# First full version of a one-core graph aggregation plus top-1 expert FFN kernel in raw Bass with hand-placed semaphores

A Trainium2 kernel in raw Bass, reviewed for correctness before it was run.

## The reference

~~~python
import numpy as np
import jax
import jax.numpy as jnp
def _softmax(x, axis=-1):
    return jax.nn.softmax(x, axis=axis)
def _gelu(x):
    return jax.nn.gelu(x, approximate=True)
def _silu(x):
    return jax.nn.silu(x)
def _sigmoid(x):
    return jax.nn.sigmoid(x)
def _layernorm(x, axis=-1, eps=1e-05):
    m = jnp.mean(x, axis=axis, keepdims=True)
    v = jnp.var(x, axis=axis, keepdims=True)
    return (x - m) / jnp.sqrt(v + eps)
def _scatter_add(tgt, idx, src, axis=0):
    return tgt.at[idx].add(src)
def _segment_sum(src, seg, n):
    return jax.ops.segment_sum(src, seg, n)
kernel_name = 'mk_gnn_ffn_d1_gnn_r8_890b99'
def setup_inputs(seed: int=0):
    np.random.seed(seed)
    _w = jnp.asarray
    def _rec_inputs():
        import jax
        import jax.numpy as jnp
        _gk = jax.random.key(seed)
        x = -7.329e-05 + 0.9999 * jax.random.normal(jax.random.fold_in(_gk, 1), (12500, 256), jnp.float32)
        src = jax.random.randint(jax.random.fold_in(_gk, 2), (200000,), 0, 12500, jnp.int32)
        dst = jnp.minimum((12500 * jax.random.uniform(jax.random.fold_in(_gk, 3), (200000,)) ** 2.0).astype(jnp.int32), 99999)
        _o = jnp.argsort(dst, stable=True)
        src = src[_o]
        dst = dst[_o]
        return (x, src, dst)
    x, src, dst = _rec_inputs()
    def _L0_gnn_setup():
        import jax, jax.numpy as jnp
        import numpy as np
        N = 25000
        E = 75000
        C = 256
        key = jax.random.key(seed)
        k1, k2, k3, k4, k5 = jax.random.split(key, 5)
        x = jax.random.normal(k1, (N, C), dtype=jnp.float32)
        sources = jax.random.randint(k2, (E,), 0, N, dtype=jnp.int64)
        targets = jax.random.randint(k3, (E,), 0, N, dtype=jnp.int64)
        norm = jax.random.uniform(k4, (N, 1), dtype=jnp.float32)
        std = float(np.sqrt(2.0 / (C + C)))
        weight = jax.random.normal(k5, (C, C), dtype=jnp.float32) * std
        return {'x': x, 'sources': sources, 'targets': targets, 'norm': norm, 'weight': weight}
    _L0_gnn_all = _L0_gnn_setup()
    _L0_gnn_in = {k: v for k, v in _L0_gnn_all.items() if k in ('weight',)}
    del _L0_gnn_all
    def _L0_ffn_setup():
        import jax, jax.numpy as jnp
        import numpy as np
        C = 256
        HID = 1024
        E = 8
        TEMP = 1.0
        key = jax.random.key(seed)
        ks = jax.random.split(key, 7)
        x = jax.random.normal(ks[0], (8, 2048, C), dtype=jnp.float32)
        W1 = jax.random.normal(ks[1], (C, HID), dtype=jnp.float32) * 0.02
        b1 = jnp.zeros((HID,), dtype=jnp.float32)
        Wg = jax.random.normal(ks[2], (HID, E), dtype=jnp.float32) * 0.02
        bg = jnp.zeros((E,), dtype=jnp.float32)
        Wd = jax.random.normal(ks[3], (E, HID, C), dtype=jnp.float32) * 0.02
        bd = jnp.zeros((E, C), dtype=jnp.float32)
        return {'x': x, 'W1': W1, 'b1': b1, 'Wg': Wg, 'bg': bg, 'Wd': Wd, 'bd': bd}
    _L0_ffn_all = _L0_ffn_setup()
    _L0_ffn_in = {k: v for k, v in _L0_ffn_all.items() if k in ('W1', 'b1', 'Wg', 'bg', 'Wd', 'bd')}
    del _L0_ffn_all
    return {'x': x, 'src': src, 'dst': dst, 'L0_gnn_weight': _L0_gnn_in['weight'], 'L0_ffn_W1': _L0_ffn_in['W1'], 'L0_ffn_b1': _L0_ffn_in['b1'], 'L0_ffn_Wg': _L0_ffn_in['Wg'], 'L0_ffn_bg': _L0_ffn_in['bg'], 'L0_ffn_Wd': _L0_ffn_in['Wd'], 'L0_ffn_bd': _L0_ffn_in['bd']}
def reference(x, src, dst, L0_gnn_weight, L0_ffn_W1, L0_ffn_b1, L0_ffn_Wg, L0_ffn_bg, L0_ffn_Wd, L0_ffn_bd):
    import jax
    import jax.numpy as jnp
    def _L0_gnn_ref(x, sources, targets, norm, weight):
        import jax, jax.numpy as jnp
        import numpy as np
        N = 25000
        E = 75000
        C = 256
        agg = x.at[targets].add(x[sources])
        h = norm * agg
        return h @ weight
    def _L0_ffn_ref(x, W1, b1, Wg, bg, Wd, bd):
        import jax, jax.numpy as jnp
        import numpy as np
        C = 256
        HID = 1024
        E = 8
        TEMP = 1.0
        orig_shape = x.shape
        xf = x.reshape(-1, orig_shape[-1])
        H = jax.nn.gelu(xf @ W1 + b1, approximate=False)
        probs = jax.nn.softmax((H @ Wg + bg) / TEMP, axis=-1)
        assign = jnp.argmax(probs, axis=-1)
        out = jnp.zeros_like(xf)
        for e in range(Wd.shape[0]):
            y = H @ Wd[e] + bd[e]
            sel = (assign == e)[:, None]
            out = out + jnp.where(sel, probs[:, e:e + 1] * y, 0.0)
        return out.reshape(orig_shape)
    deg = jnp.maximum(jax.ops.segment_sum(jnp.ones(dst.shape, jnp.float32), dst, num_segments=12500), 1.0)
    deg_isqrt = deg ** (-0.5)
    x = x + _L0_gnn_ref(_layernorm(x, axis=-1), src, dst, deg_isqrt[:, None], L0_gnn_weight)
    x = x + _L0_ffn_ref(_layernorm(x, axis=-1)[None], L0_ffn_W1, L0_ffn_b1, L0_ffn_Wg, L0_ffn_bg, L0_ffn_Wd, L0_ffn_bd)[0]
    return x
_drawn_inputs = setup_inputs
def setup_inputs(seed=0):
    import zlib
    import numpy as np
    out = dict(_drawn_inputs(seed))
    spreads = {'L0_ffn_b1': (0.0, 0.8), 'L0_ffn_bg': (0.0, 0.571), 'L0_ffn_bd': (0.0, 0.8)}
    factors = {'L0_ffn_W1': 3.841, 'L0_ffn_Wg': 4.103, 'L0_ffn_Wd': 4.712}
    for name, (base, spread) in spreads.items():
        noise = np.random.default_rng([zlib.crc32(name.encode()), seed]).standard_normal(out[name].shape)
        drawn = base * np.exp(spread * noise) if base else spread * noise
        out[name] = jnp.asarray(drawn.astype(out[name].dtype))
    for name, factor in factors.items():
        out[name] = (out[name] * factor).astype(out[name].dtype)
    return out
~~~

## The kernel

A first version; none has passed the check yet.

The kernel keeps the layer-normalised node rows in SBUF. It gathers neighbour rows from a DRAM table and sums them per destination tile with one-hot matmuls, where an extra column of ones yields the degree. It then applies the GNN weight and residual, normalises again, picks one expert per row and scatters the rows into per-expert regions of DRAM. Each expert's rows are run in blocks of 256, and the results are gathered back, scaled by the top probability and added to the residual. Five engine programs run side by side, ordered only by semaphores, with software rings for gathers, PSUM banks and output tiles.

~~~python
import concourse.bass as bass
from concourse import mybir
from contextlib import ExitStack
def gnn_moe_program(nc, x, src, dst, w_gnn, w1, b1, wg, bg, wd, bd, out):
    F32, I32, U32 = mybir.dt.float32, mybir.dt.int32, mybir.dt.uint32
    ALU = mybir.AluOpType
    ACT = mybir.ActivationFunctionType
    AX = mybir.AxisListType
    P = 128
    N, C = x.shape
    E = src.shape[0]
    HID = w1.shape[1]
    NE = wg.shape[1]
    EPS = 1e-5
    KC = C // P
    KH = HID // P
    NT = -(-N // P)
    LAST = N - (NT - 1) * P
    NPAD = NT * P
    LN_GROUPS = 7
    LT = NT // LN_GROUPS
    assert NT % LN_GROUPS == 0 and NT % 2 == 0
    U = 4
    RING = 4
    NB = -(-E // (U * P * RING)) * RING
    NCH = NB * U
    AGG_ITERS = NB // RING
    CROWS = -(-NCH // P)
    BROWS = -(-NB // P)
    PAD_DST = NPAD - 1
    assert N <= PAD_DST
    AW = C + 1
    BT = 2 * P
    SUPER = NT // 2
    CAP = NPAD + BT
    QMAX = (NPAD // BT + NE + 1) // 2 * 2
    G5 = 7
    N5 = NT // (2 * G5)
    assert NT == N5 * 2 * G5
    ctx = ExitStack()
    with ctx:
        def sb(name, shape, dt=F32):
            return ctx.enter_context(nc.sbuf_tensor(name, shape, dt))
        def pb(name):
            return ctx.enter_context(nc.psum_tensor(name, [P, 512], F32))
        def sem(name):
            return ctx.enter_context(nc.semaphore(name))
        table = nc.dram_tensor("xn_table", (NPAD, C), F32).ap()
        ranges_d = nc.dram_tensor("tile_ranges", (2 * BROWS, P), I32).ap()
        routed = nc.dram_tensor("routed_rows", (NE * CAP + 2 * BT, C), F32).ap()
        agg = sb("agg", [P, NT, AW])
        dst_t = sb("dst_t", [P, NCH])
        src_t = sb("src_t", [P, NCH], I32)
        gath = sb("gath", [P, RING * U, 260])
        onehot = sb("onehot", [P, RING * U, P])
        idx_ring = sb("idx_ring", [P, RING * U], U32)
        ranges = sb("ranges", [1, 2 * BROWS * P], I32)
        iota = sb("iota", [P, P])
        ident = sb("ident", [P, P])
        before = sb("before", [P, P])
        ones = sb("ones", [P, P])
        tile_base = sb("tile_base", [P, NT])
        iota8 = sb("iota8", [P, NE])
        w_sb = sb("w_sb", [P, KC, C])
        w1_sb = sb("w1_sb", [P, KC, HID])
        b1_sb = sb("b1_sb", [P, KH])
        wg_sb = sb("wg_sb", [P, KH, NE])
        bg_sb = sb("bg_sb", [NE, 1])
        wd_sb = sb("wd_sb", [P, 2, KH, C])
        bd_sb = sb("bd_sb", [P, 2, C])
        hid = sb("hid", [P, KH, BT])
        rows_t = sb("rows_t", [P, KC, BT])
        rows = sb("rows", [P, 2, C])
        agg_t = sb("agg_t", [P, KC, BT])
        xraw = sb("xraw", [P, 2, C])
        yrow = sb("yrow", [P, 2, C])
        zrow = sb("zrow", [P, 2, C])
        stats = sb("stats", [P, LT, 6])
        mv = sb("mv", [P, LT, 2])
        rstd = sb("rstd", [P, NT])
        norm = sb("norm", [P, NT])
        deg = sb("deg", [P, NT])
        nr_a = sb("nr_a", [P, NT])
        nr_b = sb("nr_b", [P, NT])
        nr_i = sb("nr_i", [P, NT], I32)
        logit_t = sb("logit_t", [NE, BT])
        logit = sb("logit", [P, 2, NE])
        max8 = sb("max8", [P, 2, 8])
        arg8 = sb("arg8", [P, 2, 8], U32)
        argf = sb("argf", [P, 2])
        pick = sb("pick", [P, 2, NE])
        place = sb("place", [P, 2, NE])
        base = sb("base", [P, NE])
        posf = sb("posf", [P, 2])
        pos_now = sb("pos_now", [P, 2], U32)
        pos_all = sb("pos_all", [P, NT], U32)
        below_max = sb("below_max", [P, NT, NE])
        prob = sb("prob", [P, NT])
        pos_ring = sb("pos_ring", [P, 2 * G5], U32)
        cnt = sb("cnt", [1, NE])
        cnt_i = sb("cnt_i", [1, NE], I32)
        cum = sb("cum", [1, NE + 2])
        zero_at = sb("zero_at", [1, NE], I32)
        q_iota = sb("q_iota", [1, QMAX])
        q_e = sb("q_e", [1, QMAX])
        q_row = sb("q_row", [1, QMAX])
        q_lo = sb("q_lo", [1, QMAX])
        q_hi = sb("q_hi", [1, QMAX])
        q_tab = sb("q_tab", [1, 2, QMAX], I32)
        q_n = sb("q_n", [1, 1], I32)
        spare = gath[:, :, :].rearrange("p a b -> p (a b)")
        dst_i = spare[:, 0:CROWS * P].bitcast(I32)
        src_i = spare[:, CROWS * P:2 * CROWS * P].bitcast(I32)
        spare2 = onehot[:, :, :].rearrange("p a b -> p (a b)")
        blk_i = spare2.bitcast(I32)
        dst_f = wd_sb[:, :, :, :].rearrange("p a b c -> p (a b c)")[:, 0:CROWS * P]
        src_f = wd_sb[:, :, :, :].rearrange("p a b c -> p (a b c)")[:, CROWS * P:2 * CROWS * P]
        blk_lo = nr_i[:, 0:BROWS]
        blk_hi = nr_i[:, BROWS:2 * BROWS]
        blk_f = nr_a[:, 0:2 * BROWS]
        range_f = rows[0:2 * BROWS, 0, 0:P]
        range_i = rows[0:2 * BROWS, 1, 0:P].bitcast(I32)
        ps_agg = [pb(f"ps_agg{r}") for r in range(RING)]
        ps_t = pb("ps_t")
        ps_m = pb("ps_m")
        ps_h = [pb(f"ps_h{i}") for i in range(2)]
        ps_gate, ps_small = ps_agg[0], ps_agg[1]
        names = """pads_set edges_in weights_in const_base consts_ready edges_float tr_done tr_copied
        blk_ready blk_tr blk_rows range_out range_in normed table_written
        idx_ready gather_turn onehot_ready sums_done sums_added sums_final
        agg_ready xraw0_in xraw1_in aggt_done aggt_copied gnn_done x1_done rows_ready rowst_done rowst_copied
        hid_done gelu_done gate_done gate_copied gatet_done pick_ready place_done pos_ready
        scat_done zero_ready tail_zeroed plan_ready blk_in wd_in0 wd_in1
        y_done y_ready y_stored prob_ready pos_put exp_done t_turn out_done0 out_done1 out_ready zeros_in spare_zeroed""".split()
        s = {n: sem(n) for n in names}
        x_in = [sem(f"x_in{g}") for g in range(LN_GROUPS)]
        gathered = [sem(f"gathered{r}") for r in range(RING)]
        visit_done = [sem(f"visit_done{r}") for r in range(RING)]
        y_in = [sem(f"y_in{i}") for i in range(2 * G5)]
        block = ctx.enter_context(nc.Block())
        def edge_rows(a):
            def pieces(w, ncol):
                full = E // (P * w)
                yield (slice(0, P), slice(0, full), a[0:full * P * w].rearrange("(j p q) -> p j q", p=P, q=w))
                rest = E - full * P * w
                n = rest // w
                yield (slice(0, n), full, a[full * P * w:full * P * w + n * w].rearrange("(p q) -> p q", q=w))
                if rest % w:
                    yield (slice(n, n + 1), full, a[E - rest % w:E].rearrange("(p q) -> p q", p=1))
            return pieces
        def load_edges(eng, a, buf, w):
            n = 0
            for p, j, part in edge_rows(a)(w, None):
                d = buf[p, j, 0:part.shape[-1]]
                eng.dma_start(d, part).then_inc(s["edges_in"], 16)
                n += 16
            return n
        CH_PIECES = 3 if (E % (P * P)) % P else 2
        BL_PIECES = 3 if (E % (P * U * P)) % (U * P) else 2
        @block.sync
        def _(sp):
            sp.wait_ge(s["pads_set"], 1)
            for g in range(LN_GROUPS):
                t0, t1 = g * LT, (g + 1) * LT
                full = t1 if t1 < NT else NT - 1
                sp.dma_start(agg[:, t0:full, 0:C],
                             x[t0 * P:full * P, :].rearrange("(t p) c -> p t c", p=P)).then_inc(x_in[g], 16)
                if full < t1:
                    sp.dma_start(agg[0:LAST, NT - 1, 0:C], x[(NT - 1) * P:N, :]).then_inc(x_in[g], 16)
                if g == 0:
                    load_edges(sp, dst, dst_i.rearrange("p (j q) -> p j q", q=P), P)
                    load_edges(sp, src, src_i.rearrange("p (j q) -> p j q", q=P), P)
                    load_edges(sp, dst, blk_i.rearrange("p (j q) -> p j q", q=U * P), U * P)
            sp.dma_start(w_sb[:, :, :], w_gnn.rearrange("(k p) c -> p k c", p=P)).then_inc(s["weights_in"], 16)
            sp.dma_start(w1_sb[:, :, :], w1.rearrange("(k p) c -> p k c", p=P)).then_inc(s["weights_in"], 16)
            sp.dma_start(wg_sb[:, :, :], wg.rearrange("(k p) c -> p k c", p=P)).then_inc(s["weights_in"], 16)
            with nc.allow_non_contiguous_dma(reason="a few bias values"):
                sp.dma_start(b1_sb[:, :], b1.rearrange("(k p) -> p k", p=P)).then_inc(s["weights_in"], 16)
                sp.dma_start(bg_sb[:, :], bg.rearrange("(p q) -> p q", q=1)).then_inc(s["weights_in"], 16)
            sp.wait_ge(s["blk_rows"], 1)
            sp.dma_start(ranges_d, range_i).then_inc(s["range_out"], 16)
            sp.wait_ge(s["range_out"], 16)
            sp.dma_start(ranges[0:1, :], ranges_d.rearrange("(o a) q -> o (a q)", o=1)).then_inc(s["range_in"], 16)
            for g in range(LN_GROUPS):
                sp.wait_ge(s["normed"], g + 1)
                sp.dma_start(table[g * LT * P:(g + 1) * LT * P, :].rearrange("(t p) c -> p t c", p=P),
                             agg[:, g * LT:(g + 1) * LT, 0:C]).then_inc(s["table_written"], 16)
            sp.wait_ge(s["zero_ready"], 1)
            sp.dma_start(routed[NE * CAP:NE * CAP + 2 * BT, :].rearrange("(a p k) c -> p a (k c)", a=2, p=P),
                         zrow[:, :, :].rearrange("p k c -> p (k c)").unsqueeze(1).to_broadcast([P, 2, 2 * C])
                         ).then_inc(s["spare_zeroed"], 16)
            with sp.Fori(0, SUPER - 1) as i:
                sp.wait_ge(s["x1_done"], i)
                sp.dma_start(xraw[:, 0, :], x[bass.ds(i * BT, P), :]).then_inc(s["xraw0_in"], 16)
                sp.dma_start(xraw[:, 1, :], x[bass.ds(i * BT + P, P), :]).then_inc(s["xraw1_in"], 16)
            sp.wait_ge(s["x1_done"], SUPER - 1)
            sp.dma_start(xraw[:, 0, :], x[(NT - 2) * P:(NT - 1) * P, :]).then_inc(s["xraw0_in"], 16)
            sp.dma_start(xraw[0:LAST, 1, :], x[(NT - 1) * P:N, :]).then_inc(s["xraw1_in"], 16)
            sp.wait_ge(s["plan_ready"], 1)
            for e in range(NE):
                at = sp.value_load(zero_at[0:1, e:e + 1], min_val=0, max_val=NE * CAP)
                sp.dma_start(routed[bass.ds(at, BT), :].rearrange("(p k) c -> p k c", p=P),
                             zrow[:, :, :]).then_inc(s["tail_zeroed"], 16)
            sp.wait_ge(s["tail_zeroed"], NE * 16)
            sp.wait_ge(s["scat_done"], SUPER * 32)
            sp.wait_ge(s["spare_zeroed"], 16)
            steps = sp.value_load(q_n[0:1, 0:1], min_val=1, max_val=QMAX // 2)
            with sp.Fori(0, steps) as i:
                for h in range(2):
                    e = sp.value_load(q_tab[0:1, 0, bass.ds(2 * i + h, 1)], min_val=0, max_val=NE - 1)
                    row = sp.value_load(q_tab[0:1, 1, bass.ds(2 * i + h, 1)], min_val=0, max_val=NE * CAP + BT)
                    sp.wait_ge(s["y_ready"], 2 * i + h)
                    sp.dma_start(rows[:, :, :], routed[bass.ds(row, BT), :].rearrange("(p k) c -> p k c", p=P)
                                 ).then_inc(s["blk_in"], 16)
                    sp.dma_start(wd_sb[:, h, :, :],
                                 wd[bass.ds(e, 1), :, :].rearrange("o (k p) c -> p (o k) c", p=P)
                                 ).then_inc(s[f"wd_in{h}"], 16)
                    sp.dma_start(bd_sb[:, h, :], bd[bass.ds(e, 1), :].to_broadcast([P, C])).then_inc(s[f"wd_in{h}"], 16)
                    sp.wait_ge(s["y_ready"], 2 * i + h + 1)
                    sp.dma_start(routed[bass.ds(row, BT), :].rearrange("(p k) c -> p k c", p=P),
                                 yrow[:, :, :]).then_inc(s["y_stored"], 16)
                    sp.wait_ge(s["y_stored"], 32 * i + 16 * h + 16)
            sp.sem_inc(s["blk_ready"], 1)
            with sp.Fori(0, N5 - 1) as i:
                for h in range(2):
                    sp.wait_ge(s["out_ready"], 2 * i + h + 1)
                    sp.dma_start(out[bass.ds((2 * i + h) * (G5 * P), G5 * P), :].rearrange("(t p) c -> p t c", p=P),
                                 gath[:, h * G5:(h + 1) * G5, 0:C]).then_inc(s[f"out_done{h}"], 16)
            sp.wait_ge(s["out_ready"], 2 * N5 - 1)
            t0 = (2 * N5 - 2) * G5
            sp.dma_start(out[t0 * P:(t0 + G5) * P, :].rearrange("(t p) c -> p t c", p=P),
                         gath[:, 0:G5, 0:C]).then_inc(s["out_done0"], 16)
            t0 += G5
            sp.wait_ge(s["out_ready"], 2 * N5)
            sp.dma_start(out[t0 * P:(NT - 1) * P, :].rearrange("(t p) c -> p t c", p=P),
                         gath[:, G5:2 * G5 - 1, 0:C]).then_inc(s["out_done1"], 16)
            sp.dma_start(out[(NT - 1) * P:N, :], gath[0:LAST, 2 * G5 - 1, 0:C]).then_inc(s["out_done1"], 16)
            sp.wait_ge(s["out_done0"], 16 * N5)
            sp.wait_ge(s["out_done1"], 16 * (N5 + 1))
        @block.gpsimd
        def _(pool):
            pool.memset(ident[:, :], 0.0).then_inc(s["const_base"], 1)
            pool.memset(before[:, :], 1.0).then_inc(s["const_base"], 1)
            pool.iota(iota[:, :], pattern=[[1, P]], base=0, channel_multiplier=0,
                      allow_small_or_imprecise_dtypes=True).then_inc(s["consts_ready"], 1)
            pool.iota(tile_base[:, :], pattern=[[P, NT]], base=0, channel_multiplier=0,
                      allow_small_or_imprecise_dtypes=True).then_inc(s["consts_ready"], 1)
            pool.iota(iota8[:, :], pattern=[[1, NE]], base=0, channel_multiplier=0,
                      allow_small_or_imprecise_dtypes=True).then_inc(s["consts_ready"], 1)
            pool.iota(base[:, :], pattern=[[CAP, NE]], base=0, channel_multiplier=0,
                      allow_small_or_imprecise_dtypes=True).then_inc(s["consts_ready"], 1)
            pool.iota(q_iota[:, :], pattern=[[1, QMAX]], base=0, channel_multiplier=0,
                      allow_small_or_imprecise_dtypes=True).then_inc(s["consts_ready"], 1)
            pool.wait_ge(s["const_base"], 2)
            pool.affine_select(out=ident[:, :], in_=ident[:, :], compare_op=ALU.not_equal, fill=1.0, base=0,
                               pattern=[[-1, P]], channel_multiplier=1).then_inc(s["consts_ready"], 1)
            pool.affine_select(out=before[:, :], in_=before[:, :], compare_op=ALU.is_gt, fill=0.0, base=0,
                               pattern=[[1, P]], channel_multiplier=-1).then_inc(s["consts_ready"], 1)
            pool.wait_ge(s["table_written"], 16 * LN_GROUPS)
            with pool.Fori(0, AGG_ITERS) as i:
                for r in range(RING):
                    pool.wait_ge(s["sums_done"], RING * i + r + 1)
                    pool.wait_ge(s["idx_ready"], RING * i + r + 1)
                    pool.sem_inc(s["gather_turn"], 1)
                    for u in range(U):
                        k = r * U + u
                        pool.indirect_dma_start(
                            gath[:, k, 0:C], None, table,
                            bass.IndirectOffsetOnAxis(ap=idx_ring[:, k:k + 1], axis=0)).then_inc(gathered[r], 16)
            with pool.Fori(0, SUPER) as i:
                pool.wait_ge(s["pos_ready"], i + 1)
                pool.sem_inc(s["gather_turn"], 1)
                for a in range(2):
                    pool.indirect_dma_start(
                        routed, bass.IndirectOffsetOnAxis(ap=pos_now[:, a:a + 1], axis=0),
                        rows[:, a, :], None).then_inc(s["scat_done"], 16)
            pool.wait_ge(s["blk_ready"], 1)
            with pool.Fori(0, N5) as i:
                for h in range(2):
                    pool.wait_ge(s["pos_put"], 2 * i + h + 1)
                    pool.sem_inc(s["gather_turn"], 1)
                    for u in range(G5):
                        k = h * G5 + u
                        pool.indirect_dma_start(
                            gath[:, k, 0:C], None, routed,
                            bass.IndirectOffsetOnAxis(ap=pos_ring[:, k:k + 1], axis=0)).then_inc(y_in[k], 16)
        @block.scalar
        def _(act):
            act.preload_act_table(ACT.Gelu)
            for j in range(0, CROWS, 4):
                m = min(4 * P, NCH - j * P)
                g = j // 4
                act.wait_ge(s["tr_done"], 2 * g + 2)
                act.copy(src_t[:, j * P:j * P + m], ps_m[:, 0:m] if g % 2 == 0 else ps_h[1][:, 0:m]
                         ).then_inc(s["tr_copied"], 1)
            act.drain()
            with act.Fori(0, AGG_ITERS) as i:
                for r in range(RING):
                    act.wait_ge(gathered[r], i * (16 * U))
                    act.copy(idx_ring[:, r * U:(r + 1) * U],
                             src_t[:, bass.ds(i * (RING * U) + r * U, U)]).then_inc(s["idx_ready"], 1)
            def hidden(first):
                for k in range(KH):
                    act.wait_ge(s["hid_done"], first + k + 1)
                    act.activation(hid[:, k, :], ps_h[k % 2][:, 0:BT], ACT.Gelu,
                                   bias=b1_sb[:, k:k + 1]).then_inc(s["gelu_done"], 1)
            act.wait_ge(s["weights_in"], 80)
            with act.Fori(0, SUPER) as i:
                act.wait_ge(s["gate_done"], i)
                hidden(KH * i)
            act.wait_ge(s["plan_ready"], 1)
            steps = act.value_load(q_n[0:1, 0:1], min_val=1, max_val=QMAX // 2)
            with act.Fori(0, steps) as i:
                for h in range(2):
                    act.wait_ge(s["y_done"], 2 * i + h)
                    hidden(KH * SUPER + KH * (2 * i + h))
            act.wait_ge(s["blk_ready"], 1)
            act.activation(below_max[:, :, :], below_max[:, :, :], ACT.Exp).then_inc(s["exp_done"], 1)
        @block.vector
        def _(dve):
            def rsqrt(y, v, n):
                a, b, i = nr_a[:, 0:n], nr_b[:, 0:n], nr_i[:, 0:n]
                dve.tensor_scalar(i, v.bitcast(I32), 1, None, ALU.logical_shift_right)
                dve.tensor_scalar(a, v, -0.5, None, ALU.mult)
                dve.drain()
                dve.tensor_scalar(i, i, -1.0, float(0x5F3759DF), ALU.mult, ALU.add)
                dve.drain()
                guess = i.bitcast(F32)
                for step in range(4):
                    old = guess if step == 0 else y
                    dve.tensor_tensor(b, old, old, ALU.mult)
                    dve.drain()
                    dve.tensor_tensor(b, b, a, ALU.mult)
                    dve.drain()
                    dve.scalar_tensor_tensor(y, b, 1.5, old, ALU.add, ALU.mult)
                    dve.drain()
            dve.memset(agg[:, NT - 1, :], 0.0)
            dve.memset(dst_i, PAD_DST)
            dve.memset(src_i, 0)
            dve.memset(blk_i, PAD_DST)
            dve.memset(zrow[:, :, :], 0.0).then_inc(s["zero_ready"], 1)
            dve.memset(xraw[:, :, :], 0.0)
            dve.memset(ones[:, :], 1.0)
            dve.drain()
            dve.sem_inc(s["pads_set"], 1)
            dve.wait_ge(s["edges_in"], 16 * (2 * CH_PIECES + BL_PIECES))
            dve.tensor_copy(dst_f, dst_i).then_inc(s["edges_float"], 1)
            dve.tensor_copy(src_f, src_i).then_inc(s["edges_float"], 1)
            bl = blk_i.rearrange("p (j q) -> p j q", q=U * P)
            dve.tensor_reduce(blk_lo, bl, AX.X, ALU.min)
            dve.tensor_reduce(blk_hi, bl, AX.X, ALU.max)
            dve.drain()
            dve.tensor_scalar(nr_i[:, 0:2 * BROWS], nr_i[:, 0:2 * BROWS], P.bit_length() - 1, None,
                              ALU.arith_shift_right)
            dve.drain()
            dve.tensor_copy(blk_f, nr_i[:, 0:2 * BROWS]).then_inc(s["blk_ready"], 1)
            for j in range(0, CROWS, 4):
                m = min(4 * P, NCH - j * P)
                g = j // 4
                dve.wait_ge(s["tr_done"], 2 * g + 1)
                dve.tensor_copy(dst_t[:, j * P:j * P + m], ps_t[:, 0:m] if g % 2 == 0 else ps_h[0][:, 0:m]
                                ).then_inc(s["tr_copied"], 1)
            dve.wait_ge(s["blk_tr"], 1)
            dve.tensor_copy(range_f, ps_agg[0][0:2 * BROWS, 0:P])
            dve.drain()
            dve.tensor_copy(range_i, range_f).then_inc(s["blk_rows"], 1)
            for g in range(LN_GROUPS):
                dve.wait_ge(x_in[g], 32 if g == LN_GROUPS - 1 else 16)
                with dve.Fori(0, LT) as t:
                    dve.bn_stats(stats[:, bass.ds(t, 1), :].rearrange("p a b -> p (a b)"),
                                 agg[:, bass.ds(t + g * LT, 1), 0:C].rearrange("p a b -> p (a b)"))
                dve.drain()
                with dve.Fori(0, LT) as t:
                    dve.bn_aggr(mv[:, bass.ds(t, 1), :].rearrange("p a b -> p (a b)"),
                                stats[:, bass.ds(t, 1), :].rearrange("p a b -> p (a b)"))
                dve.drain()
                dve.tensor_scalar(deg[:, 0:LT], mv[:, :, 1], EPS, None, ALU.add)
                dve.drain()
                rsqrt(rstd[:, 0:LT], deg[:, 0:LT], LT)
                with dve.Fori(0, LT) as t:
                    row = agg[:, bass.ds(t + g * LT, 1), 0:C].rearrange("p a b -> p (a b)")
                    dve.tensor_scalar(row, row, mv[:, bass.ds(t, 1), 0], rstd[:, bass.ds(t, 1)],
                                      ALU.subtract, ALU.mult)
                dve.drain()
                dve.sem_inc(s["normed"], 1)
            dve.memset(agg[:, :, C], 0.0)
            dve.memset(gath[:, :, C], 1.0)
            dve.drain()
            dve.wait_ge(s["consts_ready"], 7)
            dve.wait_ge(s["range_in"], 16)
            dve.sem_inc(s["sums_done"], RING)
            made = [dve.alloc_register(f"made{r}") for r in range(RING)]
            for r in range(RING):
                dve.reg_mov(made[r], 0)
            def make_onehot(i, r, t):
                before_this = dve.snap(made[r])
                dve.wait_ge(visit_done[r], before_this)
                for u in range(U):
                    k = r * U + u
                    q = dve.tensor_scalar(onehot[:, k, :], iota[:, :], tile_base[:, bass.ds(t, 1)],
                                          dst_t[:, bass.ds(i * (RING * U) + k, 1)], ALU.add, ALU.is_equal)
                q.then_inc(s["onehot_ready"], 1)
                dve.reg_add(made[r], made[r], 1)
            def add_sums(r, t):
                n = dve.snap(made[r])
                dve.wait_ge(visit_done[r], n)
                row = agg[:, bass.ds(t, 1), :].rearrange("p a b -> p (a b)")
                dve.tensor_tensor(row, row, ps_agg[r][:, 0:AW], ALU.add)
                dve.drain()
                dve.sem_inc(s["sums_added"], 1)
            with dve.Fori(0, AGG_ITERS) as i:
                for r in range(RING):
                    lo = dve.value_load(ranges[0:1, bass.ds(i * RING + r, 1)], min_val=0, max_val=NT - 1)
                    hi = dve.value_load(ranges[0:1, bass.ds(i * RING + r + BROWS * P, 1)], min_val=0, max_val=NT - 1)
                    with dve.Fori(lo, hi + 1) as t:
                        make_onehot(i, r, t)
                        add_sums(r, t)
                    dve.sem_inc(s["sums_done"], 1)
            dve.drain()
            dve.tensor_scalar(deg[:, :], agg[:, :, C], 1.0, None, ALU.max)
            dve.drain()
            rsqrt(norm[:, :], deg[:, :], NT)
            dve.sem_inc(s["sums_final"], 1)
            dve.wait_ge(s["weights_in"], 80)
            with dve.Fori(0, SUPER) as i:
                dve.wait_ge(s["aggt_done"], i)
                for a in range(2):
                    q = dve.tensor_scalar(yrow[:, a, :], agg[:, bass.ds(2 * i + a, 1), 0:C].rearrange("p a b -> p (a b)"),
                                          norm[:, bass.ds(2 * i + a, 1)], None, ALU.mult)
                q.then_inc(s["agg_ready"], 1)
                dve.wait_ge(s["aggt_done"], i + 1)
                dve.tensor_copy(agg_t[:, :, :].rearrange("p k t -> p (k t)"), ps_t[:, :]).then_inc(s["aggt_copied"], 1)
                dve.wait_ge(s["xraw0_in"], 16 * i + 16)
                dve.wait_ge(s["xraw1_in"], 16 * i + 16)
                dve.wait_ge(s["gnn_done"], i + 1)
                for a in range(2):
                    dve.tensor_tensor(agg[:, bass.ds(2 * i + a, 1), 0:C].rearrange("p a b -> p (a b)"),
                                      ps_m[:, a * C:(a + 1) * C], xraw[:, a, :], ALU.add)
                dve.drain()
                dve.sem_inc(s["x1_done"], 1)
                for a in range(2):
                    dve.bn_stats(stats[:, a, :], agg[:, bass.ds(2 * i + a, 1), 0:C].rearrange("p a b -> p (a b)"))
                dve.drain()
                for a in range(2):
                    dve.bn_aggr(mv[:, a, :], stats[:, a, :])
                dve.drain()
                dve.tensor_scalar(deg[:, 0:2], mv[:, 0:2, 1], EPS, None, ALU.add)
                dve.drain()
                rsqrt(rstd[:, 0:2], deg[:, 0:2], 2)
                dve.wait_ge(s["scat_done"], 32 * i)
                for a in range(2):
                    q = dve.tensor_scalar(rows[:, a, :], agg[:, bass.ds(2 * i + a, 1), 0:C].rearrange("p a b -> p (a b)"),
                                          mv[:, a, 0:1], rstd[:, a:a + 1], ALU.subtract, ALU.mult)
                q.then_inc(s["rows_ready"], 1)
                dve.wait_ge(s["rowst_done"], i + 1)
                dve.tensor_copy(rows_t[:, :, :].rearrange("p k t -> p (k t)"), ps_t[:, :]).then_inc(s["rowst_copied"], 1)
                dve.wait_ge(s["gate_done"], i + 1)
                dve.tensor_scalar(logit_t[:, :], ps_gate[0:NE, 0:BT], bg_sb[:, 0:1], None, ALU.add
                                  ).then_inc(s["gate_copied"], 1)
                dve.wait_ge(s["gatet_done"], i + 1)
                dve.tensor_copy(logit[:, :, :].rearrange("p a e -> p (a e)"), ps_small[:, 0:2 * NE])
                dve.drain()
                for a in range(2):
                    dve.max(max8[:, a, :], logit[:, a, :])
                dve.drain()
                for a in range(2):
                    dve.max_index(arg8[:, a, :], max8[:, a, :], logit[:, a, :])
                    dve.tensor_scalar(below_max[:, bass.ds(2 * i + a, 1), :].rearrange("p a e -> p (a e)"),
                                      logit[:, a, :], max8[:, a, 0:1], None, ALU.subtract)
                dve.drain()
                dve.tensor_copy(argf[:, :], arg8[:, :, 0])
                dve.drain()
                for a in range(2):
                    q = dve.tensor_scalar(pick[:, a, :], iota8[:, :], argf[:, a:a + 1], None, ALU.is_equal)
                q.then_inc(s["pick_ready"], 1)
                dve.wait_ge(s["place_done"], i + 1)
                for a in range(2):
                    dve.tensor_tensor(place[:, a, :], ps_small[:, 64 + a * NE:64 + (a + 1) * NE], base[:, :], ALU.add)
                    dve.drain()
                    dve.tensor_tensor(base[:, :], ps_small[:, 128 + a * NE:128 + (a + 1) * NE], base[:, :], ALU.add)
                    dve.drain()
                dve.tensor_tensor(place[:, :, :], place[:, :, :], pick[:, :, :], ALU.mult)
                dve.drain()
                dve.tensor_reduce(posf[:, :], place[:, :, :], AX.X, ALU.add)
                dve.drain()
                dve.tensor_copy(pos_all[:, bass.ds(2 * i, 2)], posf[:, :])
                dve.tensor_copy(pos_now[:, :], posf[:, :])
                dve.drain()
                dve.sem_inc(s["pos_ready"], 1)
            dve.tensor_scalar(cnt[:, :], iota8[0:1, :], -float(CAP), None, ALU.mult)
            dve.tensor_copy(zero_at[:, :], base[0:1, :])
            dve.drain()
            dve.tensor_tensor(cnt[:, :], cnt[:, :], base[0:1, :], ALU.add)
            dve.drain()
            dve.tensor_scalar(cnt[:, :], cnt[:, :], float(BT - 1), None, ALU.add)
            dve.drain()
            dve.tensor_copy(cnt_i[:, :], cnt[:, :])
            dve.drain()
            dve.tensor_scalar(cnt_i[:, :], cnt_i[:, :], BT.bit_length() - 1, None, ALU.arith_shift_right)
            dve.drain()
            dve.tensor_copy(cnt[:, :], cnt_i[:, :])
            dve.memset(cum[:, :], 0.0)
            dve.memset(q_e[:, :], 0.0)
            dve.memset(q_row[:, :], 0.0)
            dve.drain()
            for e in range(NE):
                dve.tensor_tensor(cum[:, e + 1:e + 2], cum[:, e:e + 1], cnt[:, e:e + 1], ALU.add)
                dve.drain()
            for e in range(NE + 1):
                dve.tensor_scalar(q_lo[:, :], q_iota[:, :], cum[:, e:e + 1], None, ALU.is_ge)
                if e < NE:
                    dve.tensor_scalar(q_hi[:, :], q_iota[:, :], cum[:, e + 1:e + 2], None, ALU.is_lt)
                    dve.drain()
                    dve.tensor_tensor(q_lo[:, :], q_lo[:, :], q_hi[:, :], ALU.mult)
                dve.drain()
                dve.tensor_scalar(q_hi[:, :], q_iota[:, :], cum[:, e:e + 1], float(BT), ALU.subtract, ALU.mult)
                dve.scalar_tensor_tensor(q_e[:, :], q_lo[:, :], float(min(e, NE - 1)), q_e[:, :], ALU.mult, ALU.add)
                dve.drain()
                dve.scalar_tensor_tensor(q_hi[:, :], q_hi[:, :], float(e * CAP), q_lo[:, :], ALU.add, ALU.mult)
                dve.drain()
                dve.tensor_tensor(q_row[:, :], q_row[:, :], q_hi[:, :], ALU.add)
                dve.drain()
            dve.tensor_copy(q_tab[:, 0, :], q_e[:, :])
            dve.tensor_copy(q_tab[:, 1, :], q_row[:, :])
            dve.tensor_scalar(cum[:, NE + 1:NE + 2], cum[:, NE:NE + 1], 1.0, None, ALU.add)
            dve.drain()
            dve.tensor_copy(q_n[:, :], cum[:, NE + 1:NE + 2])
            dve.drain()
            dve.tensor_scalar(q_n[:, :], q_n[:, :], 1, None, ALU.arith_shift_right)
            dve.drain()
            dve.sem_inc(s["plan_ready"], 1)
            steps = dve.value_load(q_n[0:1, 0:1], min_val=1, max_val=QMAX // 2)
            with dve.Fori(0, steps) as i:
                for h in range(2):
                    dve.wait_ge(s["rowst_done"], SUPER + 2 * i + h + 1)
                    dve.tensor_copy(rows_t[:, :, :].rearrange("p k t -> p (k t)"), ps_t[:, :]
                                    ).then_inc(s["rowst_copied"], 1)
                    dve.wait_ge(s["y_done"], 2 * i + h + 1)
                    dve.wait_ge(s[f"wd_in{h}"], 32 * i + 32)
                    dve.wait_ge(s["y_stored"], 32 * i + 16 * h)
                    dve.tensor_tensor(yrow[:, 0, :], ps_m[:, 0:C], bd_sb[:, h, :], ALU.add)
                    dve.tensor_tensor(yrow[:, 1, :], ps_m[:, C:2 * C], bd_sb[:, h, :], ALU.add)
                    dve.drain()
                    dve.sem_inc(s["y_ready"], 1)
            dve.wait_ge(s["exp_done"], 1)
            dve.tensor_reduce(prob[:, :], below_max[:, :, :], AX.X, ALU.add)
            dve.drain()
            dve.reciprocal(prob[:, :], prob[:, :])
            dve.drain()
            def put_places(i, h):
                if not isinstance(i, int) or i:
                    for u in range(G5):
                        dve.wait_ge(y_in[h * G5 + u], 16 * i)
                    dve.wait_ge(s[f"out_done{h}"], 16 * i)
                dve.tensor_copy(pos_ring[:, h * G5:(h + 1) * G5], pos_all[:, bass.ds((2 * i + h) * G5, G5)]
                                ).then_inc(s["pos_put"], 1)
            with dve.Fori(0, N5) as i:
                for h in range(2):
                    put_places(i, h)
                for h in range(2):
                    for u in range(G5):
                        k = h * G5 + u
                        t = (2 * i + h) * G5 + u
                        dve.wait_ge(y_in[k], 16 * i + 16)
                        dve.scalar_tensor_tensor(gath[:, k, 0:C], gath[:, k, 0:C], prob[:, bass.ds(t, 1)],
                                                 agg[:, bass.ds(t, 1), 0:C].rearrange("p a b -> p (a b)"),
                                                 ALU.mult, ALU.add)
                    dve.drain()
                    dve.sem_inc(s["out_ready"], 1)
        @block.tensor
        def _(pe):
            pe.wait_ge(s["consts_ready"], 7)
            pe.wait_ge(s["edges_float"], 2)
            df = dst_f.rearrange("p (j q) -> p j q", q=P)
            sf = src_f.rearrange("p (j q) -> p j q", q=P)
            for j in range(0, CROWS, 4):
                g = j // 4
                if g >= 2:
                    pe.wait_ge(s["tr_copied"], 2 * (g - 1))
                for f, bank in ((df, ps_t if g % 2 == 0 else ps_h[0]), (sf, ps_m if g % 2 == 0 else ps_h[1])):
                    for k in range(j, min(j + 4, CROWS)):
                        m = min(P, NCH - k * P)
                        q = pe.transpose(bank[:, (k - j) * P:(k - j) * P + m], f[0:m, k, :], ident[0:m, 0:m])
                    q.then_inc(s["tr_done"], 1)
            pe.wait_ge(s["blk_ready"], 1)
            pe.transpose(ps_agg[0][0:2 * BROWS, 0:P], blk_f, ident[:, :]).then_inc(s["blk_tr"], 1)
            pe.wait_ge(s["range_in"], 16)
            total = pe.alloc_register("visits")
            pe.reg_mov(total, 0)
            with pe.Fori(0, AGG_ITERS) as i:
                for r in range(RING):
                    lo = pe.value_load(ranges[0:1, bass.ds(i * RING + r, 1)], min_val=0, max_val=NT - 1)
                    hi = pe.value_load(ranges[0:1, bass.ds(i * RING + r + BROWS * P, 1)], min_val=0, max_val=NT - 1)
                    pe.wait_ge(gathered[r], i * (16 * U) + 16 * U)
                    pe.sem_inc(s["t_turn"], 1)
                    with pe.Fori(lo, hi + 1) as t:
                        done = pe.snap(total)
                        pe.wait_ge(s["onehot_ready"], done + 1)
                        for u in range(U):
                            k = r * U + u
                            q = pe.matmul(ps_agg[r][:, 0:AW], onehot[:, k, :], gath[:, k, 0:AW],
                                          start=(u == 0), stop=(u == U - 1))
                        q.then_inc(visit_done[r], 1)
                        pe.reg_add(total, total, 1)
            pe.wait_ge(s["weights_in"], 80)
            pe.wait_ge(s["sums_final"], 1)
            def hidden(first):
                for k in range(KH):
                    pe.wait_ge(s["gelu_done"], first + k - 1)
                    for c in range(KC):
                        q = pe.matmul(ps_h[k % 2][:, 0:BT], w1_sb[:, c, k * P:(k + 1) * P], rows_t[:, c, :],
                                      start=(c == 0), stop=(c == KC - 1))
                    q.then_inc(s["hid_done"], 1)
            def transpose_rows(get):
                for c in range(KC):
                    for a in range(2):
                        q = pe.transpose(ps_t[:, c * BT + a * P:c * BT + (a + 1) * P], get(a, c), ident[:, :])
                return q
            pe.sem_inc(s["gelu_done"], 0) if False else None
            with pe.Fori(0, SUPER) as i:
                pe.wait_ge(s["rowst_copied"], i)
                pe.wait_ge(s["agg_ready"], i + 1)
                transpose_rows(lambda a, c: yrow[:, a, c * P:(c + 1) * P]).then_inc(s["aggt_done"], 1)
                pe.wait_ge(s["aggt_copied"], i + 1)
                pe.wait_ge(s["x1_done"], i)
                for a in range(2):
                    for c in range(KC):
                        q = pe.matmul(ps_m[:, a * C:(a + 1) * C], agg_t[:, c, a * P:(a + 1) * P], w_sb[:, c, :],
                                      start=(c == 0), stop=(c == KC - 1))
                q.then_inc(s["gnn_done"], 1)
                pe.wait_ge(s["rows_ready"], i + 1)
                transpose_rows(lambda a, c: rows[:, a, c * P:(c + 1) * P]).then_inc(s["rowst_done"], 1)
                pe.wait_ge(s["rowst_copied"], i + 1)
                hidden_at = KH * i
                for k in range(KH):
                    if k >= 2:
                        pe.wait_ge(s["gelu_done"], hidden_at + k - 1)
                    for c in range(KC):
                        q = pe.matmul(ps_h[k % 2][:, 0:BT], w1_sb[:, c, k * P:(k + 1) * P], rows_t[:, c, :],
                                      start=(c == 0), stop=(c == KC - 1))
                    q.then_inc(s["hid_done"], 1)
                pe.wait_ge(s["gelu_done"], hidden_at + KH)
                for k in range(KH):
                    q = pe.matmul(ps_gate[0:NE, 0:BT], wg_sb[:, k, :], hid[:, k, :], start=(k == 0), stop=(k == KH - 1))
                q.then_inc(s["gate_done"], 1)
                pe.wait_ge(s["gate_copied"], i + 1)
                for a in range(2):
                    q = pe.transpose(ps_small[:, a * NE:(a + 1) * NE], logit_t[:, a * P:(a + 1) * P], ident[0:NE, 0:NE])
                q.then_inc(s["gatet_done"], 1)
                pe.wait_ge(s["pick_ready"], i + 1)
                both = pick[:, :, :].rearrange("p a e -> p (a e)")
                pe.matmul(ps_small[:, 64:64 + 2 * NE], before[:, :], both, start=True, stop=True)
                pe.matmul(ps_small[:, 128:128 + 2 * NE], ones[:, :], both, start=True, stop=True
                          ).then_inc(s["place_done"], 1)
            pe.wait_ge(s["plan_ready"], 1)
            steps = pe.value_load(q_n[0:1, 0:1], min_val=1, max_val=QMAX // 2)
            with pe.Fori(0, steps) as i:
                for h in range(2):
                    b = 2 * i + h
                    pe.wait_ge(s["blk_in"], 16 * b + 16)
                    pe.wait_ge(s["rowst_copied"], b + SUPER)
                    transpose_rows(lambda a, c: rows[:, a, c * P:(c + 1) * P]).then_inc(s["rowst_done"], 1)
                    pe.wait_ge(s["rowst_copied"], b + SUPER + 1)
                    for k in range(KH):
                        if k >= 2:
                            pe.wait_ge(s["gelu_done"], KH * b + KH * SUPER + k - 1)
                        for c in range(KC):
                            q = pe.matmul(ps_h[k % 2][:, 0:BT], w1_sb[:, c, k * P:(k + 1) * P], rows_t[:, c, :],
                                          start=(c == 0), stop=(c == KC - 1))
                        q.then_inc(s["hid_done"], 1)
                    pe.wait_ge(s["gelu_done"], KH * b + KH * SUPER + KH)
                    pe.wait_ge(s[f"wd_in{h}"], 32 * i + 32)
                    pe.wait_ge(s["y_ready"], b)
                    for a in range(2):
                        for k in range(KH):
                            q = pe.matmul(ps_m[:, a * C:(a + 1) * C], hid[:, k, a * P:(a + 1) * P],
                                          wd_sb[:, h, k, :], start=(k == 0), stop=(k == KH - 1))
                    q.then_inc(s["y_done"], 1)
def kernel(x, src, dst, L0_gnn_weight, L0_ffn_W1, L0_ffn_b1, L0_ffn_Wg, L0_ffn_bg, L0_ffn_Wd, L0_ffn_bd):
    import numpy as np
    import concourse.bacc as bacc
    from concourse.bass_utils import run_bass_kernel_spmd
    nc = bacc.Bacc("TRN2", target_bir_lowering=False, num_devices=1)
    arrays, args = {}, []
    for name, a in (("x", x), ("src", src), ("dst", dst), ("w_gnn", L0_gnn_weight), ("w1", L0_ffn_W1),
                    ("b1", L0_ffn_b1), ("wg", L0_ffn_Wg), ("bg", L0_ffn_bg), ("wd", L0_ffn_Wd), ("bd", L0_ffn_bd)):
        a = np.ascontiguousarray(a)
        arrays[name] = a
        args.append(nc.dram_tensor(name, a.shape, mybir.dt.from_np(a.dtype), kind="ExternalInput").ap())
    out = nc.dram_tensor("out", x.shape, mybir.dt.float32, kind="ExternalOutput").ap()
    gnn_moe_program(nc, *args, out)
    r = run_bass_kernel_spmd(nc, [arrays], core_ids=[0])
    return r.results[0]["out"]
~~~

## The check

The check is the build for the chip, then a run in the instruction-level simulator with its race detector on. The run must end, and the outputs must be finite and agree with the reference within bounds. The ways it can end:

A. it passes
B. a data race: two accesses to the same memory (SBUF, PSUM or DRAM) that nothing orders, a PSUM bank conflict among them
C. a semaphore race: a wait that different increments can meet, or an increment or clear that is not ordered with a wait and can change what the wait sees
D. deadlock or hang: instructions wait on each other for ever, whether the build finds the cycle, the simulator stops, or the run times out
E. NaN or inf turns up in an output or on the way
F. wrong values: finite, but they differ from the reference by more than the check allows
G. a read of memory that was never written or still holds another tile's data, or an access out of bounds
H. the build refuses the kernel: no space, an operand or instruction that the hardware rules do not allow, or a check of the builder such as low-precision accumulation
I. the chip stops the program with an error

## The review, before the run

Sizes: N=12500, NT=98, LAST=84, NB=392, NCH=1568, CROWS=13, BROWS=4, AGG_ITERS=98, SUPER=49, CAP=12800, QMAX=58, N5=7. SBUF comes to about 204 KB per partition, under the roughly 208 KiB usable. PSUM uses exactly 8 banks. About 87 semaphores are in use.

**Start-up transposes (least trusted).** CROWS=13 gives groups g=0..3. Even groups use `ps_t` and `ps_m`; odd groups use `ps_h[0]` and `ps_h[1]`. DVE empties `ps_t`/`ps_h[0]` and ACT empties `ps_m`/`ps_h[1]`. Both increment the same `tr_copied`.

Before reusing a bank pair, PE runs `pe.wait_ge(s["tr_copied"], 2 * (g - 1))`, which at g=2 means at least 2. The intended pair is DVE(0) and ACT(0). PE issues g=0 and g=1 without waiting, so `tr_done` reaches 4, and either engine may finish both of its copies first:
- ACT(0)+ACT(1) also gives 2, with `ps_t` still unread by DVE.
- DVE(0)+DVE(1) also gives 2, with `ps_m` still unread by ACT.

Nothing orders DVE's increments against ACT's. The first alternative is realistic. After the second `edges_float` increment, DVE still runs two 2048-element `tensor_reduce` ops at about 2.1 us each, plus the shift and cast, before its first copy. ACT has nothing else to do. At g=3 the wait for 4 is likewise met by three DVE copies and one ACT copy. Different increments can meet this wait, and the PSUM reuse behind it is unprotected. A count per engine would cure this.

**`blk_ready` used twice.** DVE raises it to 1 at start-up for `blk_f`. SP raises it again after the expert loop. Pool and ACT then wait for only 1, so the early increment satisfies them.
- DVE waits for `y_stored` of the previous block only, so the i=0 gathers from `routed` are not ordered after the last `yrow` store.
- Later trips are ordered through `out_done0/1`.
- Whether bytes really overlap depends on expert 7's count and on whether the last block is the spare one.
- ACT's Exp is safe, because `plan_ready` covers `below_max`.

**Aggregation ring: safe.** `sums_done` starts at 4, and pool's wait for 4i+r+1 means that block (i-1,r) has been added. `gathered[r]` is awaited only at full totals of 64 per trip. `idx_ring` is rewritten after `gathered[r] >= 64*i`. `visit_done[r]` and `made[r]` agree visit by visit. Table reads wait for all 112 of `table_written`.

**Edge loads: safe.** Each of the three layouts has 3 pieces, giving 9×16=144, which matches the wait. Padding is preset before `pads_set`. Pad edges go to row 12543, which is never output.

**Super loop: safe.** `ps_t` is freed by `rowst_copied` and `aggt_copied`, `ps_m` by `x1_done`, and `ps_h` by `gelu_done >= 8i+k-1`. `hid` is protected by `gate_done`, `rows` by `scat_done >= 32*i`, and `pos_now` by the same wait. Accumulation groups in one bank run one after another, so a later start clears only bits of finished groups.

**Expert loop: safe.** `wd_in{h}` has two DMAs per use and is awaited at 32i+32. `rowst_*` counts are offset by 49. At most 57 blocks fit QMAX. Each expert's tail is zeroed for 256 rows, and the spare block is zeroed too, so no unwritten DRAM row is read.

**Output: safe.** The loop makes 6 stores per half. The last half ends with two DMAs, which matches 16*(N5+1).

**Numerics: sound.** Four Newton steps polish the reciprocal square root. The selected probability is 1/sum(exp(l-max)). Indices stay exact in fp32.

**Build risk.** Some builder calls, such as bitcasts and dynamic slices with rearrange, cannot be confirmed by reading.

No cycle of waits was found. The start-up transposes come first in time. Their fault is two unordered engines counting on one semaphore with an intermediate threshold, so the semaphore race is likelier to be named than the PSUM conflict behind it.

A 3%, B 24%, C 52%, D 3%, E 1%, F 6%, G 3%, H 7%, I 1%.

Forecast: C.

## The result

The version failed with a data race.

~~~text
PsumBankConflict: PSUM bank conflict (core 0): DVE READ(ps_t) and the earlier PE WRITE(ps_t) both use PSUM bank 4, partitions 0-31, and nothing orders them: the earlier instruction is PE instruction #20 and engine DVE is only synchronized with PE instructions through #4. Two engines may not access one 2048-byte PSUM bank within the same 32-partition quadrant at the same time, reads included and whether or not their bytes overlap (here partitions 0-127 on PE and 0-127 on DVE): the bank is one single-ported RAM per partition and the hardware does not arbitrate. On trn2 the NEFF runs to completion and NRT reports TRAINIUM_NC_ERROR_TYPE_PSUM_COLLISION (NRT_EXEC_COMPLETED_WITH_ERR, code 1004), a colliding read can return corrupted data and a colliding Activation or DVE write is mostly dropped; measured for every pairing of a PE write, an Activation read or write and a DVE read or write in one block, clean across quadrants and across banks. Order the two with a semaphore wait, or put them on different banks. (neuron-cc's scheduler fences such pairs, in a pass concourse does not run; Tile serializes the accesses to each PSUM bank.)
Prior Instruction I-2521 :  PE Matmult out=[dt.float32@ps_t_set+384:[[512, 128], [1, 128]]] in=[dt.float32@ident_set:[[128, 128], [1, 128]], dt.float32@wd_sb_set+1408:[[4096, 128], [1, 128]]] start_tensor_calc=True stop_tensor_calc=True is_transpose=True tile_size=(128, 128) tile_position=(0, 0)  update:S[tr_done]++1
Current Instruction I-774 : DVE TensorCopy wait:S[tr_done]>=1 out=[dt.float32@dst_t_set:[[1568, 128], [1, 512]]] in=[dt.float32@ps_t_set:[[512, 128], [1, 512]]]  update:S[tr_copied]++1
~~~

## The repair

A later version passed the same check. Against the failing version:

~~~diff
--- before.py
+++ after.py
@@ -125,9 +125,9 @@
         ps_m = pb("ps_m")
         ps_h = [pb(f"ps_h{i}") for i in range(2)]
         ps_gate, ps_small = ps_agg[0], ps_agg[1]
-        names = """pads_set edges_in weights_in const_base consts_ready edges_float tr_done tr_copied
+        names = """pads_set edges_in weights_in const_base consts_ready edges_float tr_done dst_copied src_copied
         blk_ready blk_tr blk_rows range_out range_in normed table_written
-        idx_ready gather_turn onehot_ready sums_done sums_added sums_final
+        idx_ready gather_turn sp_turn onehot_ready sums_done sums_added sums_final
         agg_ready xraw0_in xraw1_in aggt_done aggt_copied gnn_done x1_done rows_ready rowst_done rowst_copied
         hid_done gelu_done gate_done gate_copied gatet_done pick_ready place_done pos_ready
         scat_done zero_ready tail_zeroed plan_ready blk_in wd_in0 wd_in1
@@ -191,6 +191,7 @@
                          ).then_inc(s["spare_zeroed"], 16)
             with sp.Fori(0, SUPER - 1) as i:
                 sp.wait_ge(s["x1_done"], i)
+                sp.sem_inc(s["sp_turn"], 1)
                 sp.dma_start(xraw[:, 0, :], x[bass.ds(i * BT, P), :]).then_inc(s["xraw0_in"], 16)
                 sp.dma_start(xraw[:, 1, :], x[bass.ds(i * BT + P, P), :]).then_inc(s["xraw1_in"], 16)
             sp.wait_ge(s["x1_done"], SUPER - 1)
@@ -210,6 +211,7 @@
                     e = sp.value_load(q_tab[0:1, 0, bass.ds(2 * i + h, 1)], min_val=0, max_val=NE - 1)
                     row = sp.value_load(q_tab[0:1, 1, bass.ds(2 * i + h, 1)], min_val=0, max_val=NE * CAP + BT)
                     sp.wait_ge(s["y_ready"], 2 * i + h)
+                    sp.sem_inc(s["sp_turn"], 1)
                     sp.dma_start(rows[:, :, :], routed[bass.ds(row, BT), :].rearrange("(p k) c -> p k c", p=P)
                                  ).then_inc(s["blk_in"], 16)
                     sp.dma_start(wd_sb[:, h, :, :],
@@ -217,13 +219,16 @@
                                  ).then_inc(s[f"wd_in{h}"], 16)
                     sp.dma_start(bd_sb[:, h, :], bd[bass.ds(e, 1), :].to_broadcast([P, C])).then_inc(s[f"wd_in{h}"], 16)
                     sp.wait_ge(s["y_ready"], 2 * i + h + 1)
+                    sp.sem_inc(s["sp_turn"], 1)
                     sp.dma_start(routed[bass.ds(row, BT), :].rearrange("(p k) c -> p k c", p=P),
                                  yrow[:, :, :]).then_inc(s["y_stored"], 16)
                     sp.wait_ge(s["y_stored"], 32 * i + 16 * h + 16)
+                    sp.sem_inc(s["sp_turn"], 1)
             sp.sem_inc(s["blk_ready"], 1)
             with sp.Fori(0, N5 - 1) as i:
                 for h in range(2):
                     sp.wait_ge(s["out_ready"], 2 * i + h + 1)
+                    sp.sem_inc(s["sp_turn"], 1)
                     sp.dma_start(out[bass.ds((2 * i + h) * (G5 * P), G5 * P), :].rearrange("(t p) c -> p t c", p=P),
                                  gath[:, h * G5:(h + 1) * G5, 0:C]).then_inc(s[f"out_done{h}"], 16)
             sp.wait_ge(s["out_ready"], 2 * N5 - 1)
@@ -292,7 +297,7 @@
                 g = j // 4
                 act.wait_ge(s["tr_done"], 2 * g + 2)
                 act.copy(src_t[:, j * P:j * P + m], ps_m[:, 0:m] if g % 2 == 0 else ps_h[1][:, 0:m]
-                         ).then_inc(s["tr_copied"], 1)
+                         ).then_inc(s["src_copied"], 1)
             act.drain()
             with act.Fori(0, AGG_ITERS) as i:
                 for r in range(RING):
@@ -359,7 +364,7 @@
                 g = j // 4
                 dve.wait_ge(s["tr_done"], 2 * g + 1)
                 dve.tensor_copy(dst_t[:, j * P:j * P + m], ps_t[:, 0:m] if g % 2 == 0 else ps_h[0][:, 0:m]
-                                ).then_inc(s["tr_copied"], 1)
+                                ).then_inc(s["dst_copied"], 1)
             dve.wait_ge(s["blk_tr"], 1)
             dve.tensor_copy(range_f, ps_agg[0][0:2 * BROWS, 0:P])
             dve.drain()
@@ -370,9 +375,8 @@
                     dve.bn_stats(stats[:, bass.ds(t, 1), :].rearrange("p a b -> p (a b)"),
                                  agg[:, bass.ds(t + g * LT, 1), 0:C].rearrange("p a b -> p (a b)"))
                 dve.drain()
-                with dve.Fori(0, LT) as t:
-                    dve.bn_aggr(mv[:, bass.ds(t, 1), :].rearrange("p a b -> p (a b)"),
-                                stats[:, bass.ds(t, 1), :].rearrange("p a b -> p (a b)"))
+                for t in range(LT):
+                    dve.bn_aggr(mv[:, t, :], stats[:, t, :])
                 dve.drain()
                 dve.tensor_scalar(deg[:, 0:LT], mv[:, :, 1], EPS, None, ALU.add)
                 dve.drain()
@@ -576,7 +580,8 @@
             for j in range(0, CROWS, 4):
                 g = j // 4
                 if g >= 2:
-                    pe.wait_ge(s["tr_copied"], 2 * (g - 1))
+                    pe.wait_ge(s["dst_copied"], g - 1)
+                    pe.wait_ge(s["src_copied"], g - 1)
                 for f, bank in ((df, ps_t if g % 2 == 0 else ps_h[0]), (sf, ps_m if g % 2 == 0 else ps_h[1])):
                     for k in range(j, min(j + 4, CROWS)):
                         m = min(P, NCH - k * P)
@@ -644,6 +649,7 @@
                     q = pe.matmul(ps_gate[0:NE, 0:BT], wg_sb[:, k, :], hid[:, k, :], start=(k == 0), stop=(k == KH - 1))
                 q.then_inc(s["gate_done"], 1)
                 pe.wait_ge(s["gate_copied"], i + 1)
+                pe.sem_inc(s["t_turn"], 1)
                 for a in range(2):
                     q = pe.transpose(ps_small[:, a * NE:(a + 1) * NE], logit_t[:, a * P:(a + 1) * P], ident[0:NE, 0:NE])
                 q.then_inc(s["gatet_done"], 1)
~~~

## Which parts matter

Each of these was run through the same check:

- the repair without its part at lines 194 to 213 (from `sp.dma_start(xraw[:, 0, :], x[bass.ds(i * BT, P), :]).then_inc(s["xraw`) of the failing version: passed the check
- the repair without its part at lines 220 to 223 (from `sp.dma_start(routed[bass.ds(row, BT), :].rearrange("(p k) c -> p k c",`) of the failing version: passed the check

## Why

**The fault.** Two engines count on one semaphore, and PE waits for an intermediate total. DVE empties `ps_t` or `ps_h[0]` and ACT empties `ps_m` or `ps_h[1]`. Both copies ended in `.then_inc(s["tr_copied"], 1)`. Before it reuses a pair of banks, PE ran `pe.wait_ge(s["tr_copied"], 2 * (g - 1))`. That expression assumes that a count of 2 means one copy by each engine.

**Counting out the message.** With N = 12500 and E = 200000, NCH is 1568 and CROWS is 13. The loop `for j in range(0, CROWS, 4)` therefore runs g = 0..3. Groups 0 to 2 each issue four transposes for `df` and four for `sf`.

- PE #1 to #4 write `ps_t` (g = 0), and #4 raises `tr_done` to 1. #5 to #8 write `ps_m`.
- #9 to #16 are g = 1, into `ps_h[0]` and `ps_h[1]`. Neither group waits on `tr_copied`, so `tr_done` reaches 4 with no copy needed.
- #17 to #20 are g = 2, back in `ps_t`. #20 is k = 11. Its input offset 11 × 128 = 1408 and output offset 3 × 128 = 384 match `wd_sb_set+1408` and `ps_t_set+384`.

The current DVE instruction waits for `tr_done` >= 1, so it is the g = 0 copy. This also explains "only synchronized with PE instructions through #4".

It is DVE's first increment of `tr_copied`, and it came after #20 in the run. So the count of 2 that let PE into g = 2 came from ACT alone, from its copies for g = 0 and g = 1. ACT's waits, `2 * g + 2`, are 2 and 4, and both were already met.

DVE was late because, after releasing PE with `edges_float`, it still had two `tensor_reduce` calls, a shift and a cast to run before its first copy. PE overwrote `ps_t` before DVE had finished reading it.

The wait for 4 at g = 3 has the same weakness. Three copies by one engine and one by the other would meet it.

**What removes it.** Five lines do the work: the new names `dst_copied` and `src_copied`, the two changed `then_inc` calls, and the two PE waits for `g - 1`. Only DVE increments `dst_copied`, and it does so in program order. A value of 1 therefore means that its g = 0 copy has finished, and 2 means that g = 1 has. The same holds for ACT and `src_copied`. This cures the fault, because it supplies the missing order between the DVE read and the PE write.

**What has nothing to do with it.** The `sp_turn` increments at lines 194 to 213, and those at lines 220 to 223, were each dropped alone, and the check still passed. Neither group is needed alone; dropping both together was not run.

The `sp_turn` increment in the output loop, the unrolled `bn_aggr` loop and the extra `pe.sem_inc(s["t_turn"], 1)` were not run alone. None of them touches these banks or `tr_copied` during the start-up transposes, so none can order this pair.

**Not settled.** The repair was not run with only the semaphore split. Whether the check would have reported `tr_copied` as a semaphore race, had this conflict not stopped it first, is also not shown. The second use of `blk_ready` is unchanged in the version that passed. Nothing waits for its value of 2, and whether the first gathers can meet the last store to `routed` for other inputs is open.

## On a chip

Yes: no wait in the code keeps PE off `ps_t` until DVE has read it, so on a chip `dst_t` could receive the destinations of a later group. The destinations are sorted and the tile ranges come from `blk_i`, so with these inputs such edges would match no row in their block's tile range and would be lost from the sums. By the Trainium skill's PSUM page, a true overlap in one bank and quadrant raises `PSUM_COLLISION`, ends the run with status 1004 and can return wrong data. How often the chip's own timing would show it was not run.

## The review in hindsight

The review found the cause and placed its least trust there. It named the very order that occurred: "ACT(0)+ACT(1) also gives 2, with `ps_t` still unread by DVE". It also gave the reason DVE is late, the two `tensor_reduce` calls after `edges_float`.

It then chose another letter, with C at 52% and B at 24%. The step was: "the semaphore race is likelier to be named than the PSUM conflict behind it". That was assumed, not derived.

Its own timing made the conflict likely in the run itself. If ACT makes both increments while DVE is still reducing, PE's g = 2 transposes can write `ps_t` before the g = 0 read in that very run. Nothing orders the pair, and they share a bank and its quadrants. The option for data races names PSUM bank conflicts. The code shows this access pair before any run. It does not by itself show which of two valid reports comes first.

The `blk_ready` doubt was argued fairly from the code. The version that passed leaves that code alone, so the runs neither confirm nor close it.

## What to carry to other kernels

When two engines increment one semaphore and a third waits for less than the full total, list every mix of increments that reaches the threshold, including all of them from one engine. If any mix leaves a buffer unread, give each engine its own semaphore and wait on both; a version with that change passed here. Then find which engine has extra work before its first increment, because that shows whether the bad mix is the likely one and which read is overtaken. For PSUM, make this count per bank, since an unordered read and write of one bank and quadrant by two engines is itself what this check reports as a conflict.
